# A change to a kernel

A Trainium2 kernel in raw Bass. Each change is traced through the code before it is run; then its result is given, and at the end why.

## The inputs

From the reference program:

~~~python
kernel_name = 'mk_seq_postln_d1_jaxref_r8_343fdb'
_drawn_inputs = setup_inputs
def setup_inputs(seed: int=0):
    np.random.seed(seed)
    _w = jnp.asarray
    def _L0_attn_setup():
        import jax, jax.numpy as jnp
        import numpy as np
        NUM_HEADS = 16
        HIDDEN = 128
        HEAD_DIM = HIDDEN // NUM_HEADS
        B, L = (2, 256)
        key = jax.random.key(seed)
        ks = jax.random.split(key, 5)
        scale = 1.0 / np.sqrt(HIDDEN)
        return {'x': jax.random.normal(ks[0], (B, L, HIDDEN), dtype=jnp.float32), 'Wq': jax.random.normal(ks[1], (HIDDEN, HIDDEN), dtype=jnp.float32) * scale, 'Wk': jax.random.normal(ks[2], (HIDDEN, HIDDEN), dtype=jnp.float32) * scale, 'Wv': jax.random.normal(ks[3], (HIDDEN, HIDDEN), dtype=jnp.float32) * scale, 'Wo': jax.random.normal(ks[4], (HIDDEN, HIDDEN), dtype=jnp.float32) * scale}
    _L0_attn_in = _L0_attn_setup()
    def _L0_ffn_setup():
        import jax, jax.numpy as jnp
        import numpy as np
        B, L, D = (2, 128, 128)
        HID, E, K = (256, 8, 2)
        key = jax.random.key(seed)
        ks = jax.random.split(key, 4)
        std = 0.02
        return {'x': jax.random.normal(ks[0], (B, L, D), dtype=jnp.float32), 'router_scale': jnp.ones((D,), dtype=jnp.float32), 'router_w': jax.random.normal(ks[1], (D, E), dtype=jnp.float32) * std, 'gating_w': jax.random.normal(ks[2], (E, 2, HID, D), dtype=jnp.float32) * std, 'linear_w': jax.random.normal(ks[3], (E, HID, D), dtype=jnp.float32) * std, 'per_expert_scale': jnp.ones((E,), dtype=jnp.float32)}
    _L0_ffn_in = _L0_ffn_setup()
    _d = {'L0_attn_x': _L0_attn_in['x'], 'L0_attn_Wq': _L0_attn_in['Wq'], 'L0_attn_Wk': _L0_attn_in['Wk'], 'L0_attn_Wv': _L0_attn_in['Wv'], 'L0_attn_Wo': _L0_attn_in['Wo'], 'L0_ffn_router_scale': _L0_ffn_in['router_scale'], 'L0_ffn_router_w': _L0_ffn_in['router_w'], 'L0_ffn_gating_w': _L0_ffn_in['gating_w'], 'L0_ffn_linear_w': _L0_ffn_in['linear_w'], 'L0_ffn_per_expert_scale': _L0_ffn_in['per_expert_scale']}
    _x0 = _d['L0_attn_x']
    _d['L0_attn_x'] = jax.random.normal(jax.random.fold_in(jax.random.key(seed), 1), (1, 2048, 128), dtype=_x0.dtype)
    del _x0
    return _d
def setup_inputs(seed=0):
    import zlib
    import numpy as np
    out = dict(_drawn_inputs(seed))
    spreads = {'L0_ffn_router_scale': (1.0, 0.6), 'L0_ffn_per_expert_scale': (1.0, 0.6)}
    factors = {'L0_attn_Wq': 3.459,
     'L0_ffn_router_w': 8.0,
     'L0_ffn_gating_w': 8.0,
     'L0_ffn_linear_w': 8.0}
    for name, (base, spread) in spreads.items():
        noise = np.random.default_rng([zlib.crc32(name.encode()), seed]).standard_normal(out[name].shape)
        drawn = base * np.exp(spread * noise) if base else spread * noise
        out[name] = jnp.asarray(drawn.astype(out[name].dtype))
    for name, factor in factors.items():
        out[name] = (out[name] * factor).astype(out[name].dtype)
    return out
~~~

## The kernel

This version passes the check below. Parts that the changes do not touch are left out, as marked.

~~~python
from contextlib import ExitStack
import concourse.bass as bass
from concourse import mybir
from concourse.alu_op_type import AluOpType as ALU
F32 = mybir.dt.float32
F32R = mybir.dt.float32r
I32 = mybir.dt.int32
U32 = mybir.dt.uint32
ACT = mybir.ActivationFunctionType
AX = mybir.AxisListType
P = 128
D = 128
T = 2048
CHUNKS = T // P
GROUP = 4
GROUPS = CHUNKS // GROUP
PAIR = 2
PAIRS = CHUNKS // PAIR
PE_PAIRS = (2, 4, 6)
POOL_PAIRS = (1, 3, 5, 7)
V_CHUNK = CHUNKS - 2
BATCHES = ((0, 1), (1, 3), (3, 5), (5, 7), (7, 8))
H, HD = 16, 8
HE = HD + 1
KV = H * HE * HD
HEADS = [(0, 6), (6, 12), (12, 16)]
E, K, HID = 8, 2, 256
HB = HID // P
REGION = T + P
SPARE = E * REGION
BUFS = 8
FULL = T * K // P
TILES = FULL + E - 1
ROUNDS, REST = divmod(TILES, BUFS)
NSPARE = TILES - FULL
PADS = E + NSPARE
ROW = D + 2
LN_EPS, RMS_EPS, DEN_MIN = 1e-5, 1e-6, 1e-6
BELOW = -3.0e38
CONST = {}
_at = 0
for _name, _n in (("tri", P), ("stri", P), ("ident", P), ("ones", P), ("block", H * HE), ("desc", GROUP * E),
                  ("tok", K * GROUP), ("ebase", E), ("tile", TILES), ("half", GROUP), ("pad", PADS)):
    CONST[_name] = (_at, _at + _n)
    _at += _n
NCONST = _at
class Steps:
    def __init__(self, eng, sem):
        self.eng, self.sem, self.base, self.n = eng, sem, 0, 0
    def start(self, base):
        self.base, self.n = base, 0
    def ready(self, last=0):
        self.eng.wait_ge(self.sem, self.base + self.n - last)
    def did(self, ins):
        ins.then_inc(self.sem, 1)
        self.n += 1
    def chain(self, ins):
        self.did(ins)
        self.ready()
def build(nc, xT, x, wqkv, wo, rw, rscale, pes, gate_w, lin_w, consts, out):
    zbuf = nc.dram_tensor("zbuf", (SPARE + NSPARE * P, ROW), F32, kind="Internal").ap()
    both = nc.dram_tensor("both", (K * T + PADS * P, D), F32, kind="Internal").ap()
    with ExitStack() as ctx:
        def sb(name, shape, dt=F32):
            return ctx.enter_context(nc.sbuf_tensor(name, shape, dt))
        def bank(name, shape):
            return ctx.enter_context(nc.psum_tensor(name, shape, F32))
        def sem(name):
            return ctx.enter_context(nc.semaphore(name))
        C = sb("C", [P, NCONST])
        def const(name):
            a, b = CONST[name]
            return C[:, a:b]
# ... lines 74 to 108 left out
        ysum = sb("ysum", [P, GROUP])
# ... lines 110 to 119 left out
        R = {n: sb("r_" + n, [P, GROUP, E]) for n in names}
# ... lines 121 to 158 left out
        s1, s2, res = pl[:, :, 0], pl[:, :, 1], pl[:, :, 0]
        fstat = sb("fstat", [P, CHUNKS, 6])
        fmv = sb("fmv", [P, CHUNKS, 2])
        fvar = sb("fvar", [P, CHUNKS])
        frs = sb("frs", [P, CHUNKS])
        fshift = sb("fshift", [P, CHUNKS])
        B = [bank(f"bank{i}", [P, 512]) for i in range(8)]
# ... lines 166 to 170 left out
        inter_ps, rank_ps = B[6][:, 0:H * HE], B[6][:, 256:256 + 2 * GROUP * E]
        y_ps, lg_ps = B[7][:, 0:D], B[7][:, 256:256 + GROUP * E]
        sum_ps = {g: B[i][:, 0:PAIR * D] for i, g in enumerate(PE_PAIRS)}
        gate_ps, zinT_ps, actT_ps, yout_ps = B[0:2], B[2:4], B[4:6], B[6:8]
        w_loaded = sem("w_loaded")
# ... lines 176 to 192 left out
        state_used = sem("state_used")
        inter_done = sem("inter_done")
        state_done = sem("state_done")
        inter_used = sem("inter_used")
        o_done = sem("o_done")
        oTp_done = sem("oTp_done")
        oT_done = sem("oT_done")
        y_done = sem("y_done")
        summed = sem("summed")
        den_done = sem("den_done")
        rden_done = sem("rden_done")
        y_used = sem("y_used")
        negm_done = sem("negm_done")
        ssq_done = sem("ssq_done")
        vare_done = sem("vare_done")
        rstd_done = sem("rstd_done")
        shift_done = sem("shift_done")
        z_done = sem("z_done")
        zsq_done = sem("zsq_done")
        v_z_done = sem("v_z_done")
        v_zsq_done = sem("v_zsq_done")
        zTp_done = sem("zTp_done")
        zT_done = sem("zT_done")
        lg_done = sem("lg_done")
        lgs_done = sem("lgs_done")
        zsqe_done = sem("zsqe_done")
        rrms_done = sem("rrms_done")
        dlog_done = sem("dlog_done")
        elog_done = sem("elog_done")
        ind_done = sem("ind_done")
        rank_done = sem("rank_done")
        rank_used = sem("rank_used")
        y_moved = sem("y_moved")
        rows_done = sem("rows_done")
        route_done = sem("route_done")
        scattered = sem("scattered")
        scattered2 = sem("scattered2")
        z_saved = sem("z_saved")
# ... lines 231 to 246 left out
        placed = [sem(f"placed{j}") for j in range(BUFS)]
        pl_loaded = [sem(f"pl_loaded{g}") for g in range(PAIRS)]
        s1_done = sem("s1_done")
        s1v_done = sem("s1v_done")
        s2_done = sem("s2_done")
        sum_done = sem("sum_done")
        fstat_done = sem("fstat_done")
        fmv_done = sem("fmv_done")
        fvar_done = sem("fvar_done")
        frs_done = sem("frs_done")
        fshift_done = sem("fshift_done")
        res_done = sem("res_done")
        res_v_done = sem("res_v_done")
# ... lines 260 to 263 left out
        def is_last(g):
            return isinstance(g, int) and g == GROUPS - 1
        def has_own(g):
            return isinstance(g, int) and g == GROUPS - 2
        def rows_of(g):
            return rows2 if has_own(g) else rows
        def slot_of(g):
            return slot2 if has_own(g) else slot
        def wait_for_rows(eng, g):
            if not has_own(g):
                eng.wait_ge(scattered, 16 * (K * GROUP * (g - 1 if is_last(g) else g) + 1))
        def total_of(g):
            c = slice(PAIR * g, PAIR * g + PAIR)
            return sum_ps[g].rearrange("p (c d) -> p c d", d=D) if g in PE_PAIRS else s2[:, c, :]
        def exists(g, m):
            return not isinstance(g, int) or 0 <= GROUP * g + m < CHUNKS
        def groups(eng, step, start=lambda g: None):
            for m in range(-2, 2):
                step(0, m, None)
            for m in range(2, 6):
                step(0, m, None)
            with eng.Fori(1, GROUPS - 1) as g:
                start(g)
                for m in range(2, 6):
                    step(g, m, m - 2)
            start(GROUPS - 1)
            for m in range(2, 6):
                step(GROUPS - 1, m, m - 2)
        def at(k):
            return slice(k, k + 1) if isinstance(k, int) else bass.ds(k, 1)
        def after(eng, signal, count):
            if not (isinstance(count, int) and count <= 0):
                eng.wait_ge(signal, count)
        def tiles(eng, *stages):
            def step(k, n, rounds=0):
                for lag, stage in stages:
                    if not isinstance(k, int) or 0 <= k - lag < TILES:
                        stage(k - lag, (n - lag) % BUFS, rounds + (n - lag) // BUFS)
            for k in range(REST):
                step(k, k)
            with eng.Fori(0, ROUNDS) as i:
                for b in range(BUFS):
                    step(BUFS * i + (REST + b), REST + b, i)
            for k in range(TILES, TILES + max(lag for lag, _ in stages)):
                step(k, k)
        block = ctx.enter_context(nc.Block())
        @block.sync
        def _(sp):
# ... lines 312 to 320 left out
            def save_z(g):
                if is_last(g):
                    sp.wait_ge(z_done, GROUP * g + GROUP // 2)
                    sp.wait_ge(v_z_done, GROUP // 2)
                else:
                    sp.wait_ge(z_done, GROUP * g + GROUP)
                sp.dma_start(zall[:, bass.ds(GROUP * g, GROUP), :], zs[:, :, :]).then_inc(z_saved, 16)
            def load(g):
                for j in range(GROUP):
                    n = GROUP * g + j
                    sp.wait_ge(qkv_done, n - GROUP + 1)
                    sp.dma_start(xTs[:, j, :], xT[:, bass.ds(n * P, P)]).then_inc(xT_loaded[j], 16)
                if not isinstance(g, int):
                    save_z(g - 2)
# ... lines 335 to 345 left out
            sp.wait_ge(pads_done, 1)
            end = sp.alloc_register("rows_end")
            for e in range(E):
                sp.reg_load(end, cnt_i[0:1, e:e + 1])
                at = sp.snap(end, min_val=0, max_val=SPARE - P)
                sp.dma_start(zbuf[bass.ds(at, P), :], pads[:, e, :]).then_inc(padded, 16)
            sp.dma_start(zbuf[SPARE:, :].rearrange("(b p) r -> p b r", p=P), pads[:, E:, :]).then_inc(padded, 16)
# ... lines 353 to 358 left out
            sp.wait_ge(padded, 16 * (E + 1))
            sp.wait_ge(scattered, 16 * (K * (CHUNKS - GROUP) + 1))
            sp.wait_ge(scattered2, 16 * K * GROUP)
            for b in range(BUFS):
# ... lines 363 to 366 left out
                    sp.reg_load(row, tile_r[0:1, bass.ds(k, 1)])
                    at = sp.snap(row, min_val=0, max_val=SPARE + (NSPARE - 1) * P)
                    sp.wait_ge(placed[b], 16 * i)
                    sp.dma_start(zin[:, b, :], zbuf[bass.ds(at, P), :]).then_inc(zin_loaded[b], 16)
            for k in range(BUFS * ROUNDS, TILES):
                b = k % BUFS
                sp.reg_load(row, tile_r[0:1, k:k + 1])
                at_row = sp.snap(row, min_val=0, max_val=SPARE + (NSPARE - 1) * P)
                sp.wait_ge(placed[b], 16 * ROUNDS)
                sp.dma_start(zin[:, b, :], zbuf[bass.ds(at_row, P), :]).then_inc(zin_loaded[b], 16)
            for b in range(BUFS):
                sp.wait_ge(placed[b], 16 * (ROUNDS + (b < REST)))
            for g in range(PAIRS):
                a = K * g * PAIR * P
                sp.dma_start(pl[:, g * PAIR:(g + 1) * PAIR, :, :].rearrange("p c k d -> p c (k d)"),
                             both[a:a + K * PAIR * P, :].rearrange("(c p k) d -> p c (k d)", p=P, k=K))\
                  .then_inc(pl_loaded[g], 16)
            for g in range(PAIRS):
                sp.wait_ge(res_done, PAIR * (g + 1) - (g == PAIRS - 1))
                if g == PAIRS - 1:
                    sp.wait_ge(res_v_done, 1)
                sp.dma_start(out[g * PAIR * P:(g + 1) * PAIR * P, :].rearrange("(c p) d -> p c d", p=P),
                             res[:, g * PAIR:(g + 1) * PAIR, :]).then_inc(stored, 16)
            sp.wait_ge(stored, 16 * PAIRS)
        @block.gpsimd
        def _(pool):
            pool.dma_start(w_r0[:, :], rw).then_inc(scattered, 16)
            pool.memset(v1[:, :, :], 1.0).then_inc(pool_set_up, 1)
            pool.memset(pads[:, :, :], 0.0).then_inc(pool_set_up, 1)
            pool.wait_ge(c_loaded, 16)
            pool.wait_ge(pool_set_up, 2)
            pool.tensor_copy(pads[:, :, D + 1].bitcast(I32), const("pad"))\
                .then_inc(pads_done, 1)
            def outer(g, m):
                n, s = GROUP * g + m, m % GROUP
                pool.wait_ge(phi_done, n + 1)
                after(pool, pre_done, 3 * (n - GROUP + 1))
                a = v1[:, s, :].rearrange("p (h e) -> p h e", e=HE).unsqueeze(3).to_broadcast([P, H, HE, HD])
                b = qk[:, s, D:2 * D].rearrange("p (h d) -> p h d", d=HD).unsqueeze(2).to_broadcast([P, H, HE, HD])
                pool.tensor_tensor(kv[:, s, :].rearrange("p (h e d) -> p h e d", e=HE, d=HD), a, b,
                                   ALU.mult).then_inc(kv_done, 1)
            def norm_pow(g):
                pool.wait_ge(vare_done, g + 1)
                pool.tensor_tensor(rstd[:, :], vare[:, :], const("half"), ALU.pow).then_inc(rstd_done, 1)
            def rms_pow(g):
                pool.wait_ge(zsqe_done, g + 1)
                pool.tensor_tensor(rrms[:, :], zsqe[:, :], const("half"), ALU.pow).then_inc(rrms_done, 1)
            def scatter(g, part=range(GROUP), of_rank=range(K)):
                pool.wait_ge(route_done, g + 1)
                for j in part:
                    pool.wait_ge(rows_done, GROUP * g + j + 1)
                    for r in of_rank:
                        c = r * GROUP + j
                        pool.indirect_dma_start(
                            zbuf, bass.IndirectOffsetOnAxis(ap=slot_of(g)[:, c:c + 1].bitcast(U32), axis=0),
                            rows_of(g)[:, j, r, :], None)\
                            .then_inc(scattered2 if has_own(g) else scattered, 16)
            def step(g, m, route):
                if route == 0:
# ... lines 426 to 436 left out
            for m in range(-2, 2):
                step(0, m, None)
            for g in range(GROUPS):
                for m in range(2, 6):
                    step(g, m, m - 2 if g else None)
            last = GROUPS - 1
            norm_pow(last)
            scatter(last - 1, (0,), (0,))
            rms_pow(last)
            scatter(last - 1, (0,), (1,))
            scatter(last - 1, (1, 2, 3))
            scatter(last)
            def place(k, b):
                pool.wait_ge(yout_done, k + 1)
                pool.sem_inc(scatter_go, 1)
                pool.indirect_dma_start(
                    both, bass.IndirectOffsetOnAxis(ap=zin[:, b, D + 1:D + 2].bitcast(U32), axis=0),
                    yout[:, b, :], None).then_inc(placed[b], 16)
            with pool.Fori(0, ROUNDS) as i:
                for b in range(BUFS):
                    place(BUFS * i + b, b)
            for k in range(BUFS * ROUNDS, TILES):
                place(k, k % BUFS)
            def power(n):
                a, b = (PAIR * g for g in BATCHES[n])
                pool.wait_ge(fvar_done, n + 1)
                pool.tensor_tensor(frs[:, a:b], fvar[:, a:b], const("half")[:, 0:b - a], ALU.pow)\
                    .then_inc(frs_done, 1)
            def add(g):
                c = slice(PAIR * g, PAIR * g + PAIR)
                pool.wait_ge(pl_loaded[g], 16)
                pool.tensor_tensor(s1[:, c, :], pl[:, c, 0, :], pl[:, c, 1, :], ALU.add).then_inc(s1_done, 1)
            add(1)
            add(3)
            power(0)
            add(5)
            power(1)
            add(7)
            power(2)
            power(3)
            power(4)
        @block.tensor
        def _(pe):
            def project(g, m):
                n = GROUP * g + m
                pe.wait_ge(xT_loaded[m % GROUP], 16 * (g + m // GROUP + 1))
                after(pe, act_in, 3 * n)
                pe.matmul(qkv_ps[:, 0:3 * D], xTs[:, m % GROUP, :], w_qkv[:, :], start=True, stop=True)\
                  .then_inc(qkv_done, 1)
            def prefix(g, m):
                n, s = GROUP * g + m, m % GROUP
                pe.wait_ge(phi_done, n + 1)
                after(pe, oT_done, n - 1)
                pe.transpose(qT_ps, qk[:, s, 0:D], const("ident")).then_inc(qTp_done, 1)
                pe.wait_ge(kv_done, n + 1)
                for b, (h0, h1) in enumerate(HEADS):
                    after(pe, pre_used, 3 * (n - 1) + b + 1 if not isinstance(g, int) or n else 0)
                    c0, c1 = h0 * HE * HD, h1 * HE * HD
                    pe.matmul(pre_ps[b][:, 0:c1 - c0], const("tri"), kv[:, s, c0:c1], start=True, stop=True)\
                      .then_inc(pre_done, 1)
            def state(g, m):
                n, s = GROUP * g + m, m % GROUP
                pe.wait_ge(state_used, n + 1)
                pe.matmul(state_ps, qk[:, s, D:2 * D], v1[:, s, :], start=False, stop=False,
                          skip_group_check=True).then_inc(state_done, 1)
                pe.wait_ge(qT_done, n + 1)
                after(pe, inter_used, n)
                pe.matmul(inter_ps, qT[:, m % 2, :], state_m[:, m % 2, :], start=True, stop=True)\
                  .then_inc(inter_done, 1)
            def turn_o(g, m):
                n = GROUP * g + m
                pe.wait_ge(o_done, n + 1)
                pe.wait_ge(qT_done, n + 2 if exists(g, m + 1) else CHUNKS)
                pe.transpose(oT_ps, o[:, m % 2, :], const("ident")).then_inc(oTp_done, 1)
            def put_out(g, m):
                n = GROUP * g + m
                after(pe, y_used, n)
                pe.matmul(y_ps, const("ident"), xs[:, at(n), :].rearrange("p c d -> p (c d)"),
                          start=True, stop=False)
                pe.wait_ge(oT_done, n + 1)
                pe.matmul(y_ps, oT[:, m % 2, :], w_o[:, :], start=False, stop=True).then_inc(y_done, 1)
            def turn_z(g):
                pe.wait_ge(z_done, GROUP * g + GROUP)
                for i in range(GROUP):
                    t = pe.transpose(turn_ps[:, i * P:(i + 1) * P], zs[:, i, :], const("ident"))
                t.then_inc(zTp_done, 1)
            def logits(g):
                pe.wait_ge(zT_done, g + 1)
                for i in range(GROUP):
                    t = pe.matmul(lg_ps[:, E * i:E * i + E], zT[:, i, :], w_r[:, :], start=True, stop=True)
                t.then_inc(lg_done, 1)
            def turn_last_z():
                pe.wait_ge(z_done, CHUNKS - GROUP // 2)
                for i in range(GROUP // 2):
                    t = pe.transpose(turn_ps[:, i * P:(i + 1) * P], zs[:, i, :], const("ident"))
                t.then_inc(zTp_done, 1)
                pe.wait_ge(v_z_done, GROUP // 2)
                pe.wait_ge(act_in, 3 * CHUNKS)
                for i in range(GROUP // 2, GROUP):
                    t = pe.transpose(qkv_ps[:, i * P:(i + 1) * P], zs[:, i, :], const("ident"))
                t.then_inc(zTp_done, 1)
            def last_logits():
                for i in range(GROUP):
                    if i % (GROUP // 2) == 0:
                        pe.wait_ge(zT_done, GROUPS + i // (GROUP // 2))
                    t = pe.matmul(lg_ps[:, E * i:E * i + E], zT[:, i, :], w_r[:, :], start=True, stop=True)
                t.then_inc(lg_done, 1)
            def ranks(g):
                pe.wait_ge(ind_done, g + 1)
                flat = R["ind"][:, :, :].rearrange("p c e -> p (c e)")
                n = GROUP * E
                pe.matmul(rank_ps[:, 0:n], const("stri"), flat, start=True, stop=True).then_inc(rank_done, 1)
                pe.matmul(rank_ps[:, n:2 * n], const("ones"), flat, start=True, stop=True).then_inc(rank_done, 1)
            def clear_state():
                pe.wait_ge(c_loaded, 16)
                pe.wait_ge(set_up, 1)
                pe.matmul(state_ps, zero[:, 0:P], zero[:, :], start=True, stop=False, skip_group_check=True)\
                  .then_inc(state_zero, 1)
            pe.wait_ge(w_loaded, 16)
            def step(g, m, route):
                if route == 2:
                    if exists(g, m - 1):
                        prefix(g, m - 1)
                    if exists(g, m + 2):
                        project(g, m + 2)
                    pe.wait_ge(qT_done, GROUP * g + m if exists(g, m - 1) else CHUNKS)
                    turn_z(g - 1)
                    if exists(g, m - 1):
                        state(g, m - 1)
                    pe.wait_ge(y_used, GROUP * g + m - 2 if exists(g, m - 3) else CHUNKS)
                    logits(g - 1)
                    if exists(g, m - 2):
# ... lines 569 to 603 left out
            def look_up(k, b):
                pe.reg_load(expert[b % 4], tile_e[0:1, at(k)])
            def expert_of(b):
                return pe.snap(expert[b % 4], min_val=0, max_val=E - 1)
            def turn_in(k, b, rnd):
                pe.wait_ge(zin_loaded[b], 16 * (rnd + 1))
                pe.transpose(zinT_ps[b % 2][:, 0:P], zin[:, b, 0:D], const("ident")).then_inc(zinTp_done, 1)
            def gates(k, b, rnd):
                e = expert_of(b)
                hi, lo = w_hi[:, bass.ds(e, 1), :], w_lo[:, bass.ds(e, 1), :]
                hi, lo = (w.rearrange("p e h -> p (e h)") for w in (hi, lo))
                pe.wait_ge(zin_lo_done, k + 1)
                g = gate_ps[b % 2][:, :]
                pe.matmul(g, zin_hi[:, b % 2, :], hi, start=True, stop=False)
                pe.matmul(g, zin_hi[:, b % 2, :], lo, start=False, stop=False)
                pe.matmul(g, zin_lo[:, b % 2, :], hi, start=False, stop=True).then_inc(gate_done, 1)
                if not isinstance(k, int) or k + 1 < TILES:
                    look_up(k + 1, b + 1)
            def output(k, b, rnd):
                e = expert_of(b)
                pe.wait_ge(actT_done, k + 1)
                for h in range(HB):
                    mm = pe.matmul(yout_ps[b % 2][:, 0:D], actT[:, b % 2, h, :],
                                   w_l[:, bass.ds(e * (HB * D) + h * D, D)], start=(h == 0), stop=(h == HB - 1))
                mm.then_inc(yp_done, 1)
            def turn_act(k, b, rnd):
                pe.wait_ge(act_done, k + 1)
                for h in range(HB):
                    mm = pe.transpose(actT_ps[b % 2][:, h * P:(h + 1) * P], act[:, b % 2, h * P:(h + 1) * P],
                                      const("ident"))
                mm.then_inc(actTp_done, 1)
# ... lines 635 to 641 left out
            pe.wait_ge(yout_done, TILES)
            for g in PE_PAIRS:
                c = slice(PAIR * g, PAIR * g + PAIR)
                pe.matmul(sum_ps[g], const("ident"), zall[:, c, :].rearrange("p c d -> p (c d)"),
                          start=True, stop=False)
            for g in PE_PAIRS:
                c = slice(PAIR * g, PAIR * g + PAIR)
                pe.wait_ge(pl_loaded[g], 16)
                pe.matmul(sum_ps[g], const("ident"), pl[:, c, 0, :], start=False, stop=False)
                pe.matmul(sum_ps[g], const("ident"), pl[:, c, 1, :], start=False, stop=True).then_inc(sum_done, 1)
        @block.scalar
        def _(ac):
            def inputs(g, m):
                n = GROUP * g + m
                ac.wait_ge(qkv_done, n + 1)
                after(ac, phi_done, n - 1)
                ac.activation(eqk[:, m % 2, :], qkv_ps[:, 0:2 * D], ACT.Exp).then_inc(act_in, 1)
                ac.activation(rqk[:, m % 2, :], qkv_ps[:, 0:2 * D], ACT.Relu).then_inc(act_in, 1)
                after(ac, state_done, n - GROUP + 1)
                after(ac, kv_done, n - GROUP + 1)
                ac.activation(v1[:, m % GROUP, :].rearrange("p (h e) -> p h e", e=HE)[:, :, 0:HD],
                              qkv_ps[:, 2 * D:3 * D].rearrange("p (h d) -> p h d", d=HD),
                              ACT.Copy).then_inc(act_in, 1)
            def copy_qT(g, m):
                n = GROUP * g + m
                ac.wait_ge(qTp_done, n + 1)
                after(ac, inter_done, n - 1)
                ac.copy(qT[:, m % 2, :], qT_ps).then_inc(qT_done, 1)
            def copy_oT(g, m):
                n = GROUP * g + m
                ac.wait_ge(oTp_done, n + 1)
                after(ac, y_done, n - 1)
                ac.copy(oT[:, m % 2, :], oT_ps).then_inc(oT_done, 1)
            def copy_y(g, m, aside):
                n, s = GROUP * g + m, m % GROUP
                ac.wait_ge(y_done, n + 1)
                after(ac, negm_done, g + m // GROUP)
                ac.activation(y[:, GROUP if aside else s, :], y_ps, ACT.Identity, accum_out=ysum[:, s:s + 1]).then_inc(y_used, 1)
            def spread(g, chunks=range(GROUP)):
                ac.wait_ge(negm_done, g + 2 if is_last(g) and GROUP - 1 in chunks else g + 1)
                after(ac, y_moved, g)
                for i in chunks:
                    after(ac, ssq_done, GROUP * g + i)
                    ac.activation(junk[:, 0, :], y[:, i, :], ACT.Square, bias=negm[:, i:i + 1],
                                  accum_out=ssq[:, i:i + 1]).then_inc(ssq_done, 1)
            def normalise(g, chunks=range(GROUP)):
                ac.wait_ge(shift_done, g + 1)
                ac.wait_ge(rstd_done, g + 1)
                after(ac, rows_done, GROUP * g)
                ac.wait_ge(z_saved, 16 * (g + 1))
                for i in chunks:
                    ac.activation(zs[:, i, :], y[:, i, :], ACT.Identity, bias=shift[:, i:i + 1],
                                  scale=rstd[:, i:i + 1]).then_inc(z_done, 1)
            def move_y(g):
                ac.wait_ge(z_done, GROUP * g + GROUP)
                ac.wait_ge(y_used, GROUP * g + GROUP + 1)
                ac.copy(y[:, 0, :], y[:, GROUP, :]).then_inc(y_moved, 1)
            def squares(g, chunks=range(GROUP)):
                for i in chunks:
                    ac.wait_ge(z_done, GROUP * g + i + 1)
                    after(ac, zsq_done, GROUP * g + i)
                    ac.activation(junk[:, 1, :], zs[:, i, :], ACT.Square,
                                  accum_out=zsq[:, i:i + 1]).then_inc(zsq_done, 1)
            def copy_zT(g):
                ac.wait_ge(zTp_done, g + 1)
                ac.copy(zT[:, :, :].rearrange("p c t -> p (c t)"), turn_ps[:, :]).then_inc(zT_done, 1)
            def copy_last_zT():
                for half, turned in enumerate((turn_ps, qkv_ps)):
                    chunks = slice(half * GROUP // 2, (half + 1) * GROUP // 2)
                    ac.wait_ge(zTp_done, GROUPS + half)
                    ac.copy(zT[:, chunks, :].rearrange("p c t -> p (c t)"),
                            turned[:, chunks.start * P:chunks.stop * P]).then_inc(zT_done, 1)
            def copy_logits(g):
                ac.wait_ge(lg_done, g + 1)
                ac.copy(lgs[:, :, :].rearrange("p c e -> p (c e)"), lg_ps).then_inc(lgs_done, 1)
            def fill_rows(g):
                if is_last(g):
                    ac.wait_ge(v_z_done, GROUP // 2)
                wait_for_rows(ac, g)
                for i in range(GROUP):
                    ac.activation(rows_of(g)[:, i, :, 0:D], zs[:, i, :].unsqueeze(1).to_broadcast([P, K, D]),
                                  ACT.Copy).then_inc(rows_done, 1)
            def exp_logits(g):
                ac.wait_ge(dlog_done, g + 1)
                ac.activation(R["elog"][:, :, :], R["dlog"][:, :, :], ACT.Exp).then_inc(elog_done, 1)
            def split_weights(i):
                ac.wait_ge(wg_loaded[i], 16)
                for e in range(i * E // GROUP, (i + 1) * E // GROUP):
                    ac.copy(w_hi[:, e, :], w_g[:, e, :]).then_inc(w_hi_done, 1)
            ac.preload_act_table_set("exp_and_others")
            ac.wait_ge(pool_set_up, 1)
            def step(g, m, route):
# ... lines 734 to 772 left out
                if route == 3:
                    if is_last(g):
                        spread(g, (3,))
                    else:
                        fill_rows(g - 1)
                if isinstance(g, int) and g == 0 and m >= 2:
# ... lines 779 to 782 left out
            normalise(last, ahead)
            squares(last, ahead)
            copy_last_zT()
            copy_logits(last)
            exp_logits(last)
            ac.preload_act_table_set("gelu_apprx_tanh_and_others")
            fill_rows(last)
            def split_zin(k, b, rnd):
                ac.wait_ge(zinTp_done, k + 1)
                ac.copy(zin_hi[:, b % 2, :], zinT_ps[b % 2][:, 0:P]).then_inc(zin_hi_done, 1)
            def gelu_gate(k, b, rnd):
                ac.wait_ge(gate_done, k + 1)
                ac.activation(gelu[:, b % 2, :], gate_ps[b % 2][:, 0:HID], ACT.Gelu_apprx_tanh).then_inc(gelu_done, 1)
            def copy_actT(k, b, rnd):
                ac.wait_ge(actTp_done, k + 1)
                ac.copy(actT[:, b % 2, :, :].rearrange("p h t -> p (h t)"), actT_ps[b % 2][:, 0:HID])\
                  .then_inc(actT_done, 1)
            tiles(ac, (0, split_zin), (1, gelu_gate), (2, copy_actT))
            for n, (first, end) in enumerate(BATCHES):
                ac.wait_ge(fshift_done, n + 1)
                ac.wait_ge(frs_done, n + 1)
                for g in range(first, end):
                    for j in range(PAIR):
                        i = PAIR * g + j
                        if i != V_CHUNK:
                            ac.activation(res[:, i, :], total_of(g)[:, j, :], ACT.Identity, bias=fshift[:, i:i + 1],
                                          scale=frs[:, i:i + 1]).then_inc(res_done, 1)
        @block.vector
        def _(ve):
            st = Steps(ve, dve_steps)
            ve.memset(zero[:, :], 0.0).then_inc(set_up, 1)
            ve.wait_ge(c_loaded, 16)
            ve.tensor_copy(tok[:, :], const("tok")).then_inc(set_up, 1)
            ve.wait_ge(wr_loaded, 32)
            ve.wait_ge(scattered, 16)
            ve.wait_ge(z_saved, 16)
            ve.tensor_scalar(w_r[:, :], w_r0[:, :], w_rs[:, 0:1], None, ALU.mult).then_inc(set_up, 1)
            st.chain(ve.tensor_copy(base[:, 0, :], const("ebase")))
            lead = st.n
            def heads(t, n=H):
                return t.rearrange("p (h e) -> p h e", e=HE)
            def features(g, m):
                n, s = GROUP * g + m, m % GROUP
                ve.wait_ge(act_in, 3 * (n + 1))
                after(ve, state_done, n - GROUP + 1)
                after(ve, kv_done, n - GROUP + 1)
                ve.scalar_tensor_tensor(out=qk[:, s, :], in0=eqk[:, m % 2, :], scalar=1.0, in1=rqk[:, m % 2, :],
                                        op0=ALU.min, op1=ALU.add).then_inc(phi_done, 1)
            def mask_state(g, m):
                n = GROUP * g + m
                if isinstance(g, int) and n < 1:
                    ve.wait_ge(state_zero, 1)
                else:
                    ve.wait_ge(state_done, n)
                after(ve, inter_done, n - 1)
                ve.tensor_tensor(state_m[:, m % 2, :], state_ps, const("block"), ALU.mult).then_inc(state_used, 1)
            def attend(g, m, between):
                n, s = GROUP * g + m, m % GROUP
                q = qk[:, s, 0:D].rearrange("p (h d) -> p h d", d=HD)
                for b, (h0, h1) in enumerate(HEADS):
                    ve.wait_ge(pre_done, 3 * n + b + 1)
                    if b == 0:
# ... lines 845 to 847 left out
                    ve.tensor_tensor(
                        prod[:, h0 * HE * HD:h1 * HE * HD].rearrange("p (h e d) -> p h e d", e=HE, d=HD),
                        pre_ps[b][:, 0:cols].rearrange("p (h e d) -> p h e d", e=HE, d=HD),
                        q[:, h0:h1, :].unsqueeze(2).to_broadcast([P, nh, HE, HD]), ALU.mult).then_inc(pre_used, 1)
                    between(b)
                ve.wait_ge(pre_used, 3 * (n + 1))
# ... lines 854 to 867 left out
                ve.wait_ge(inter_used, n + 1)
                ve.tensor_scalar(den[:, :], heads(num2[:, :])[:, :, HD], DEN_MIN, None, ALU.max).then_inc(den_done, 1)
                between(6)
                ve.wait_ge(den_done, n + 1)
# ... lines 872 to 875 left out
                ve.tensor_tensor(o[:, m % 2, :].rearrange("p (h d) -> p h d", d=HD), heads(num2[:, :])[:, :, 0:HD],
                                 rden[:, :].unsqueeze(2).to_broadcast([P, H, HD]), ALU.mult).then_inc(o_done, 1)
                between(8)
            def by_token(t):
                return t.unsqueeze(2).to_broadcast([P, GROUP, E])
            def by_rank(t):
                return t.unsqueeze(1).to_broadcast([P, K, GROUP, E])
            def tt(out, a, b, op, last=0):
                st.ready(last)
                st.did(ve.tensor_tensor(out, a, b, op))
            def ts(out, a, s1, s2, op0, op1=None, last=0):
                st.ready(last)
                st.did(ve.tensor_scalar(out, a, s1, s2, op0) if op1 is None else
                       ve.tensor_scalar(out, a, s1, s2, op0, op1))
            def reduce(out, a, op, last=0):
                st.ready(last)
                st.did(ve.tensor_reduce(out, a, AX.X, op))
            def inverse(out, a, last=0):
                st.ready(last)
                st.did(ve.reciprocal(out, a))
            def copy(out, a, last=0):
                st.ready(last)
                st.did(ve.tensor_copy(out, a))
            desc = const("desc").rearrange("p (c e) -> p c e", e=E)
            A = {n: t[:, :, :] for n, t in R.items()} | {n: t[:, :] for n, t in R1.items()}
            rank_of, tot_of = rank[:, 0], rank[:, 1]
            def mean(g, a, b):
                ve.wait_ge(y_used, GROUP * g + b)
                ve.tensor_scalar(negm[:, a:b], ysum[:, a:b], -1.0 / D, None, ALU.mult).then_inc(negm_done, 1)
            def mean_and_variance(g, i):
                if i == 1:
                    mean(g, 0, GROUP)
                if i == 4:
                    ve.wait_ge(ssq_done, GROUP * g + GROUP)
                    ve.tensor_scalar(vare[:, :], ssq[:, :], 1.0 / D, LN_EPS, ALU.mult, ALU.add)\
                      .then_inc(vare_done, 1)
                if i == 8:
                    ve.wait_ge(rstd_done, g + 1)
                    ve.wait_ge(negm_done, g + 2 if is_last(g) else g + 1)
                    ve.tensor_tensor(shift[:, :], negm[:, :], rstd[:, :], ALU.mult).then_inc(shift_done, 1)
            def choose(g, i):
                if i == 1:
# ... lines 918 to 920 left out
                    else:
                        ve.wait_ge(zsq_done, GROUP * g + GROUP)
                    ve.tensor_scalar(zsqe[:, :], zsq[:, :], D * RMS_EPS, None, ALU.add).then_inc(zsqe_done, 1)
                if i == 3:
                    ve.wait_ge(lgs_done, g + 1)
# ... lines 926 to 993 left out
            def normalise_behind():
                ve.wait_ge(shift_done, GROUPS)
                ve.wait_ge(rows_done, CHUNKS - GROUP)
                ve.wait_ge(z_saved, 16 * GROUPS)
                for i in behind:
                    ve.tensor_scalar(zs[:, i, :], y[:, i, :], rstd[:, i:i + 1], shift[:, i:i + 1], ALU.mult,
                                     ALU.add).then_inc(v_z_done, 1)
            def squares_behind():
                for i in behind:
                    ve.wait_ge(v_z_done, i - GROUP // 2 + 1)
                    if i > GROUP // 2:
                        ve.wait_ge(v_zsq_done, i - GROUP // 2)
                    ve.scalar_tensor_tensor(out=junk[:, 0, :], in0=zs[:, i, :], scalar=1.0, in1=zs[:, i, :],
                                            op0=ALU.mult, op1=ALU.mult,
                                            accum_out=zsq[:, i:i + 1]).then_inc(v_zsq_done, 1)
            parts = (mean_and_variance, lambda g, i: None, choose, weigh_and_place)
            def step(g, m, route):
                def between(i):
                    if route == 2 and i == 5 and is_last(g):
                        mean(g, 0, GROUP - 1)
                    if route is not None:
                        parts[route](g - 1, i)
# ... lines 1016 to 1033 left out
            ROUTE_STEPS = 12 + 21
# ... lines 1035 to 1052 left out
            for by, nxt in ((1, cumA), (2, cumB), (4, cumC)):
                st.did(ve.tensor_copy(nxt[:, 0:by], cum[:, 0:by]))
                st.chain(ve.tensor_tensor(nxt[:, by:E], cum[:, by:E], cum[:, 0:E - by], ALU.add))
                cum = nxt
            st.chain(ve.tensor_scalar(skip[:, :], ntile[:, :], float(-P), float(REGION), ALU.mult, ALU.add))
            a, b = CONST["tile"]
            num_t = C[0:1, a:b]
            tt(past[:, :, :], cum[0:1, :].unsqueeze(1).to_broadcast([1, TILES, E]),
               num_t.unsqueeze(2).to_broadcast([1, TILES, E]), ALU.is_le)
            st.ready()
            tt(pskip[:, :, :], past[:, :, :], skip[0:1, :].unsqueeze(1).to_broadcast([1, TILES, E]), ALU.mult)
            st.ready()
            st.chain(ve.tensor_reduce(te_f[:, :], past[:, :, :], AX.X, ALU.add))
            st.chain(ve.tensor_reduce(tr_f[:, :], pskip[:, :, :], AX.X, ALU.add))
            st.chain(ve.tensor_scalar(te_g[:, :], te_f[:, :], float(E - 1), None, ALU.min))
            st.chain(ve.tensor_copy(tile_e[:, :], te_g[:, :]))
            st.chain(ve.scalar_tensor_tensor(out=tr_g[:, :], in0=num_t, scalar=float(P), in1=tr_f[:, :],
                                             op0=ALU.mult, op1=ALU.add))
            ve.tensor_copy(tile_r[:, :], tr_g[:, :]).then_inc(table_done, 1)
            ve.wait_ge(table_done, 1)
# ... lines 1073 to 1076 left out
            def rest_zin(k, b, rnd):
                ve.wait_ge(zin_hi_done, k + 1)
                ve.tensor_tensor(zin_lo[:, b % 2, :], zinT_ps[b % 2][:, 0:P], zin_hi[:, b % 2, :].bitcast(F32),
                                 ALU.subtract).then_inc(zin_lo_done, 1)
            def activate(k, b, rnd):
                ve.wait_ge(gelu_done, k + 1)
                ve.scalar_tensor_tensor(out=act[:, b % 2, :], in0=gelu[:, b % 2, :], scalar=zin[:, b, D:D + 1],
                                        in1=gate_ps[b % 2][:, HID:2 * HID], op0=ALU.mult, op1=ALU.mult)\
                  .then_inc(act_done, 1)
            def take(k, b, rnd):
                ve.wait_ge(yp_done, k + 1)
                ve.tensor_copy(yout[:, b, :], yout_ps[b % 2][:, 0:D]).then_inc(yout_done, 1)
            tiles(ve, (0, rest_zin), (3, take), (1, activate))
            ve.wait_ge(z_saved, 16 * (GROUPS + 1))
            def total(g):
                c = slice(PAIR * g, PAIR * g + PAIR)
                if g in POOL_PAIRS:
                    ve.wait_ge(s1_done, POOL_PAIRS.index(g) + 1)
                else:
                    ve.wait_ge(pl_loaded[g], 16)
                    ve.tensor_tensor(s1[:, c, :], pl[:, c, 0, :], pl[:, c, 1, :], ALU.add).then_inc(s1v_done, 1)
                    ve.wait_ge(s1v_done, 1)
                ve.tensor_tensor(s2[:, c, :], s1[:, c, :], zall[:, c, :], ALU.add).then_inc(s2_done, 1)
            def statistics(g):
                if g in PE_PAIRS:
                    ve.wait_ge(sum_done, PE_PAIRS.index(g) + 1)
                else:
                    ve.wait_ge(s2_done, sum(h not in PE_PAIRS for h in range(g + 1)))
                for j in range(PAIR):
                    ve.bn_stats(fstat[:, PAIR * g + j, :], total_of(g)[:, j, :]).then_inc(fstat_done, 1)
            def aggregate(g):
                ve.wait_ge(fstat_done, PAIR * (g + 1))
                for i in range(PAIR * g, PAIR * g + PAIR):
                    ve.bn_aggr(fmv[:, i, :], fstat[:, i, :]).then_inc(fmv_done, 1)
            def variances(n):
                a, b = (PAIR * g for g in BATCHES[n])
                ve.wait_ge(fmv_done, b)
                ve.tensor_scalar(fvar[:, a:b], fmv[:, a:b, 1], LN_EPS, None, ALU.add).then_inc(fvar_done, 1)
            def shifts(n):
                a, b = (PAIR * g for g in BATCHES[n])
                ve.wait_ge(frs_done, n + 1)
                ve.scalar_tensor_tensor(out=fshift[:, a:b], in0=fmv[:, a:b, 0], scalar=-1.0, in1=frs[:, a:b],
                                        op0=ALU.mult, op1=ALU.mult).then_inc(fshift_done, 1)
            ends = [end for _, end in BATCHES]
            for g in range(PAIRS + 1):
                if g < PAIRS and g not in PE_PAIRS:
                    total(g)
                if g:
                    aggregate(g - 1)
                if g < PAIRS:
                    statistics(g)
                if g in ends:
                    variances(ends.index(g))
                if g - 1 in ends:
                    shifts(ends.index(g - 1))
            for n in range(len(ends)):
                if ends[n] + 1 > PAIRS:
                    shifts(n)
            ve.wait_ge(fshift_done, len(BATCHES))
            ve.tensor_scalar(res[:, V_CHUNK, :], s2[:, V_CHUNK, :], frs[:, V_CHUNK:V_CHUNK + 1],
                             fshift[:, V_CHUNK:V_CHUNK + 1], ALU.mult, ALU.add).then_inc(res_v_done, 1)
def constants():
    import numpy as np
    c = np.zeros((P, NCONST), np.float32)
    i = np.arange(P)
    def put(name, v):
        a, b = CONST[name]
        c[:, a:b] = v
    put("tri", i[:, None] <= i[None, :])
    put("stri", i[:, None] < i[None, :])
    put("ident", np.eye(P))
    put("ones", 1.0)
    put("block", (i[:, None] // HD) == (np.arange(H * HE)[None, :] // HE))
    put("desc", np.tile(E - np.arange(E), GROUP)[None, :])
    put("tok", K * i[:, None] + (np.arange(K)[:, None] + K * P * np.arange(GROUP)[None, :]).reshape(1, -1))
    put("ebase", (np.arange(E) * REGION)[None, :])
    put("tile", np.arange(TILES)[None, :])
    put("half", -0.5)
    put("pad", K * T + i[:, None] + P * np.arange(PADS)[None, :])
    return c
def kernel(**inputs):
# ... lines 1158 to 1177 left out
    args = [nc.dram_tensor("in_" + k, v.shape, F32, kind="ExternalInput").ap() for k, v in arrays.items()]
    out = nc.dram_tensor("out_0", (T, D), F32, kind="ExternalOutput").ap()
# ... lines 1180 to 1183 left out
~~~

## The check

Each version is built for the chip and then run in the instruction-level simulator with its race detector on. The run must end, and the outputs must be finite and agree with the reference within bounds. A version can fail by a data race, a semaphore race, a deadlock, NaN or inf, wrong values, a read of memory that it has not written, or a refusal by the build. The simulator fills memory that was never written with NaN and refuses most reads of bytes that still belong to an earlier tile. The race detector takes semaphore waits and drains, with what follows from them, as order. Queue order serves between TensorE's matmuls and transposes, except in the row-tile case below; on another engine it does not order a compute instruction's write after an earlier compute instruction's read, whatever the distance. It also counts as data races, when nothing orders them, two engines on one PSUM bank and 32-partition quadrant, reads included; two matmuls from different row tiles of one tiling mode into one bank and quadrant; and two Pool instructions in which different Q7 cores both read or both write the same 16 partitions, the cores being counted from each operand's start partition. A wait on an engine's compute instruction covers its earlier compute instructions. Most reads of SBUF or PSUM bytes last written under another tensor's name are refused, padding included.

## Change 1, to the kernel above

~~~diff
--- before.py
+++ after.py
@@ -16,10 +16,9 @@
 GROUPS = CHUNKS // GROUP
 PAIR = 2
 PAIRS = CHUNKS // PAIR
-PE_PAIRS = (2, 4, 6)
-POOL_PAIRS = (1, 3, 5, 7)
-V_CHUNK = CHUNKS - 2
-BATCHES = ((0, 1), (1, 3), (3, 5), (5, 7), (7, 8))
+PE_PAIRS = (3, 5, 6, 7)
+POOL_PAIRS = (1, 2, 4)
+V_PAIR = PAIRS - 1
 H, HD = 16, 8
 HE = HD + 1
 KV = H * HE * HD
@@ -208,8 +207,8 @@
         rstd_done = sem("rstd_done")
         shift_done = sem("shift_done")
         z_done = sem("z_done")
+        v_z_done = sem("v_z_done")
         zsq_done = sem("zsq_done")
-        v_z_done = sem("v_z_done")
         v_zsq_done = sem("v_zsq_done")
         zTp_done = sem("zTp_done")
         zT_done = sem("zT_done")
@@ -382,9 +381,10 @@
                              both[a:a + K * PAIR * P, :].rearrange("(c p k) d -> p c (k d)", p=P, k=K))\
                   .then_inc(pl_loaded[g], 16)
             for g in range(PAIRS):
-                sp.wait_ge(res_done, PAIR * (g + 1) - (g == PAIRS - 1))
-                if g == PAIRS - 1:
-                    sp.wait_ge(res_v_done, 1)
+                if g == V_PAIR:
+                    sp.wait_ge(res_v_done, PAIR)
+                else:
+                    sp.wait_ge(res_done, PAIR * (g + 1))
                 sp.dma_start(out[g * PAIR * P:(g + 1) * PAIR * P, :].rearrange("(c p) d -> p c d", p=P),
                              res[:, g * PAIR:(g + 1) * PAIR, :]).then_inc(stored, 16)
             sp.wait_ge(stored, 16 * PAIRS)
@@ -457,24 +457,19 @@
                     place(BUFS * i + b, b)
             for k in range(BUFS * ROUNDS, TILES):
                 place(k, k % BUFS)
-            def power(n):
-                a, b = (PAIR * g for g in BATCHES[n])
-                pool.wait_ge(fvar_done, n + 1)
-                pool.tensor_tensor(frs[:, a:b], fvar[:, a:b], const("half")[:, 0:b - a], ALU.pow)\
-                    .then_inc(frs_done, 1)
+            def power(g):
+                c = slice(PAIR * g, PAIR * g + PAIR)
+                pool.wait_ge(fvar_done, g + 1)
+                pool.tensor_tensor(frs[:, c], fvar[:, c], const("half")[:, 0:PAIR], ALU.pow).then_inc(frs_done, 1)
             def add(g):
                 c = slice(PAIR * g, PAIR * g + PAIR)
                 pool.wait_ge(pl_loaded[g], 16)
                 pool.tensor_tensor(s1[:, c, :], pl[:, c, 0, :], pl[:, c, 1, :], ALU.add).then_inc(s1_done, 1)
-            add(1)
-            add(3)
-            power(0)
-            add(5)
-            power(1)
-            add(7)
-            power(2)
-            power(3)
-            power(4)
+            for g in range(PAIRS + 2):
+                if g in POOL_PAIRS:
+                    add(g)
+                if g >= 2:
+                    power(g - 2)
         @block.tensor
         def _(pe):
             def project(g, m):
@@ -676,7 +671,8 @@
                 n, s = GROUP * g + m, m % GROUP
                 ac.wait_ge(y_done, n + 1)
                 after(ac, negm_done, g + m // GROUP)
-                ac.activation(y[:, GROUP if aside else s, :], y_ps, ACT.Identity, accum_out=ysum[:, s:s + 1]).then_inc(y_used, 1)
+                ac.activation(y[:, GROUP if aside else s, :], y_ps, ACT.Identity,
+                              accum_out=ysum[:, s:s + 1]).then_inc(y_used, 1)
             def spread(g, chunks=range(GROUP)):
                 ac.wait_ge(negm_done, g + 2 if is_last(g) and GROUP - 1 in chunks else g + 1)
                 after(ac, y_moved, g)
@@ -798,15 +794,13 @@
                 ac.copy(actT[:, b % 2, :, :].rearrange("p h t -> p (h t)"), actT_ps[b % 2][:, 0:HID])\
                   .then_inc(actT_done, 1)
             tiles(ac, (0, split_zin), (1, gelu_gate), (2, copy_actT))
-            for n, (first, end) in enumerate(BATCHES):
-                ac.wait_ge(fshift_done, n + 1)
-                ac.wait_ge(frs_done, n + 1)
-                for g in range(first, end):
-                    for j in range(PAIR):
-                        i = PAIR * g + j
-                        if i != V_CHUNK:
-                            ac.activation(res[:, i, :], total_of(g)[:, j, :], ACT.Identity, bias=fshift[:, i:i + 1],
-                                          scale=frs[:, i:i + 1]).then_inc(res_done, 1)
+            for g in range(V_PAIR):
+                ac.wait_ge(fshift_done, g + 1)
+                ac.wait_ge(frs_done, g + 1)
+                for j in range(PAIR):
+                    i = PAIR * g + j
+                    ac.activation(res[:, i, :], total_of(g)[:, j, :], ACT.Identity, bias=fshift[:, i:i + 1],
+                                  scale=frs[:, i:i + 1]).then_inc(res_done, 1)
         @block.vector
         def _(ve):
             st = Steps(ve, dve_steps)
@@ -1095,7 +1089,7 @@
                 else:
                     ve.wait_ge(pl_loaded[g], 16)
                     ve.tensor_tensor(s1[:, c, :], pl[:, c, 0, :], pl[:, c, 1, :], ALU.add).then_inc(s1v_done, 1)
-                    ve.wait_ge(s1v_done, 1)
+                    ve.wait_ge(s1v_done, sum(h not in PE_PAIRS + POOL_PAIRS for h in range(g + 1)))
                 ve.tensor_tensor(s2[:, c, :], s1[:, c, :], zall[:, c, :], ALU.add).then_inc(s2_done, 1)
             def statistics(g):
                 if g in PE_PAIRS:
@@ -1108,33 +1102,31 @@
                 ve.wait_ge(fstat_done, PAIR * (g + 1))
                 for i in range(PAIR * g, PAIR * g + PAIR):
                     ve.bn_aggr(fmv[:, i, :], fstat[:, i, :]).then_inc(fmv_done, 1)
-            def variances(n):
-                a, b = (PAIR * g for g in BATCHES[n])
-                ve.wait_ge(fmv_done, b)
-                ve.tensor_scalar(fvar[:, a:b], fmv[:, a:b, 1], LN_EPS, None, ALU.add).then_inc(fvar_done, 1)
-            def shifts(n):
-                a, b = (PAIR * g for g in BATCHES[n])
-                ve.wait_ge(frs_done, n + 1)
-                ve.scalar_tensor_tensor(out=fshift[:, a:b], in0=fmv[:, a:b, 0], scalar=-1.0, in1=frs[:, a:b],
+            def variances(g):
+                c = slice(PAIR * g, PAIR * g + PAIR)
+                ve.wait_ge(fmv_done, PAIR * (g + 1))
+                ve.tensor_scalar(fvar[:, c], fmv[:, c, 1], LN_EPS, None, ALU.add).then_inc(fvar_done, 1)
+            def shifts(g):
+                c = slice(PAIR * g, PAIR * g + PAIR)
+                ve.wait_ge(frs_done, g + 1)
+                ve.scalar_tensor_tensor(out=fshift[:, c], in0=fmv[:, c, 0], scalar=-1.0, in1=frs[:, c],
                                         op0=ALU.mult, op1=ALU.mult).then_inc(fshift_done, 1)
-            ends = [end for _, end in BATCHES]
-            for g in range(PAIRS + 1):
+            for g in range(PAIRS + 2):
                 if g < PAIRS and g not in PE_PAIRS:
                     total(g)
-                if g:
+                if 1 <= g <= PAIRS:
                     aggregate(g - 1)
                 if g < PAIRS:
                     statistics(g)
-                if g in ends:
-                    variances(ends.index(g))
-                if g - 1 in ends:
-                    shifts(ends.index(g - 1))
-            for n in range(len(ends)):
-                if ends[n] + 1 > PAIRS:
-                    shifts(n)
-            ve.wait_ge(fshift_done, len(BATCHES))
-            ve.tensor_scalar(res[:, V_CHUNK, :], s2[:, V_CHUNK, :], frs[:, V_CHUNK:V_CHUNK + 1],
-                             fshift[:, V_CHUNK:V_CHUNK + 1], ALU.mult, ALU.add).then_inc(res_v_done, 1)
+                if 1 <= g <= PAIRS:
+                    variances(g - 1)
+                if g >= 2:
+                    shifts(g - 2)
+            ve.wait_ge(fshift_done, PAIRS)
+            for j in range(PAIR):
+                i = PAIR * V_PAIR + j
+                ve.tensor_scalar(res[:, i, :], total_of(V_PAIR)[:, j, :], frs[:, i:i + 1], fshift[:, i:i + 1],
+                                 ALU.mult, ALU.add).then_inc(res_v_done, 1)
 def constants():
     import numpy as np
     c = np.zeros((P, NCONST), np.float32)
~~~

### Trace

1. The hunks, in order.
   - Constants: `PE_PAIRS` becomes (3,5,6,7), `POOL_PAIRS` becomes (1,2,4). `V_PAIR = 7` replaces `V_CHUNK`, and `BATCHES` goes. `sum_ps` changes with it.
   - Semaphore list: `v_z_done` is declared one line earlier.
   - SP: the output stores wait on `res_v_done` 2 for pair 7, else on `res_done`.
   - Pool: `power` is per pair, and `add`/`power` are interleaved in a loop (`s1`, `frs`, `s1_done`, `frs_done`).
   - ACT `copy_y`: a line break only.
   - ACT tail: `res` for pairs 0 to 6, one `fshift_done`/`frs_done` wait per pair.
   - DVE `total`: the `s1v_done` target becomes a sum.
   - DVE tail: variances and shifts per pair, loop to `PAIRS + 2`, both chunks of pair 7 written by DVE.

2. PSUM banks. `sum_ps = {g: B[i][:, 0:PAIR * D] ...}` gives pair 3 bank 0, pair 5 bank 1, pair 6 bank 2, pair 7 bank 3. Each slice is 256 fp32, 1 KiB of a 2 KiB bank. Bank 3 is newly used for sums and is also `zinT_ps[1]`. Can a late reader of bank 3 meet the new `start=True` matmul? `TILES` is 32+7=39, so the last odd tile is 37. Its readers are `split_zin(37)` on ACT and `rest_zin(37)` on DVE. `rest_zin` waits `zin_hi_done`, and DVE issues it before `take(38)`. PE runs `pe.wait_ge(yout_done, TILES)` = 39 first, so DVE's earlier instructions are covered, and ACT's through them. `gelu_gate` and `activate` on banks 0 and 1 are covered through `act_done`, `actT_done` and `yp_done` the same way.

3. Accumulation. PE opens four groups, one per bank, with `start=True`, then adds both `pl` halves with `start=False`. The Trainium skill says a first matmul clears written-bits over its own 2 KiB bank and no other, so four open groups in four banks do not disturb each other. Closed.

4. `zall` for pair 7 on PE. Chunks 14 and 15 are newly read there. `save_z(GROUPS-1)` moves chunks 12 to 15 in one DMA with one completion. Pair 6 (chunks 12 and 13), which PE read before, comes from that same DMA, so any wait ordering chunk 12 waits for the full count and lands chunks 14 and 15 too. The lines just before this PE tail are left out and the wait itself is not visible; the passing version's read of pair 6 needs it, and the diff removes nothing there. Before that, `save_z` waits `v_z_done` for DVE's half of `zs`. Pairs 3 and 5 are from earlier groups' saves, on the same counter.

5. Aliasing. `s1, s2, res = pl[:, :, 0], pl[:, :, 1], pl[:, :, 0]`, so results overwrite loaded rows, all under the name `pl`. For pair 7, DVE writes `res` over `pl[...,0]` that PE reads. DVE's `statistics(7)` waits `sum_done` at index 3+1 = 4, after PE's last matmul. For pairs 3, 5 and 6, ACT writes after `fshift_done` 4, 6, 7, which DVE reaches after `sum_done` 1, 2, 3. For pairs 1, 2 and 4, Pool adds in place; DVE writes `s2` over the second half only after `s1_done` 1, 2, 3, so Pool's read is finished. ACT's later `res` write over `s1` follows DVE's read of it: `statistics` waits `s2_done`, and the shift comes after.

6. Pair 0 and counts. The only pair outside both lists is 0, so `s1v_done` target is 1, met by its own increment. `s2_done` targets: g=0 gives 1, g=1 gives 2, g=2 gives 3, g=4 gives 4, matching the order of the four totals.

7. Could Pool and DVE wait on each other? Pool order is add1, add2, power0, power1, add4, power2, power3, and so on to power7.
   - DVE g=0: total(0), statistics(0).
   - g=1: total(1) needs `s1_done` 1; aggregate(0) needs `fstat_done` 2; variances(0) brings `fvar_done` to 1.
   - g=2: total(2) needs `s1_done` 2, and add2 precedes power0. variances(1) brings `fvar_done` to 2, then shifts(0) needs `frs_done` 1, which power0 gives.
   - g=3: statistics(3) needs `sum_done` 1, variances(2), shifts(1) needs `frs_done` 2 from power1, whose `fvar_done` 2 is already there.
   - g=4: total(4) needs `s1_done` 3; add4 sits behind power1, already served. shifts(2) needs power2 with `fvar_done` 3.
   - g=8: aggregate(7), variances(7) after `fmv_done` 16, shifts(6).
   - g=9: shifts(7) needs `frs_done` 8 from power7 with `fvar_done` 8.
   No cycle. Total `fshift_done` is 8, as the final `ve.wait_ge(fshift_done, PAIRS)` asks.

8. Same-engine hazards on DVE. The skill warns that back-to-back DVE ops do not make a read-after-write safe. `aggregate(g)` waits `fstat_done`, `variances(g)` waits `fmv_done`, and shifts read `fmv` under that earlier wait and `frs` under `frs_done`. The final ops read `fshift` after `fshift_done` 8. All slices of `fstat`, `fmv`, `fvar`, `frs`, `fshift` are written once per pair, so no overwrite meets an earlier read.

9. Pool operands. `const("half")[:, 0:PAIR]` is 2 of 4 columns; `frs[:, c]` and `fvar[:, c]` are [128,2]. All are SBUF, from partition 0, so each Q7 core stays on its own partitions. Pool touches no PSUM; its `add` pairs have PSUM totals nowhere.

10. The new DVE read of PSUM. `ve.tensor_scalar(res[:, i, :], total_of(V_PAIR)[:, j, :], ...)` takes one PSUM tensor input, bank 3, with two SBUF pointer scalars of one dtype. That is legal. Does ACT touch bank 3 then? ACT stops at `range(V_PAIR)`, so its banks are 0 to 2. For those, DVE's `bn_stats` reads finish before `fshift_done` reaches g+1. PE's later matmuls go to other banks than the one DVE reads.

11. Stores. ACT gives 14 `res_done` increments; SP asks 2, 4, up to 14 for g=0 to 6, then `res_v_done` 2 for g=7. DVE gives exactly two. `stored` reaches 128. Every semaphore here has one incrementing engine. The declaration swap changes no use.

12. Values. Pair 7 uses the same formula, x·rstd − mean·rstd, over PE's sum of `zall` and both `pl` halves. The remaining left-out lines are outside the hunks.

13. Forecast: no step finds an unordered access, an unmet count or an illegal operand. The riskiest new access is the sum into bank 3 and its reuse by DVE, closed by `pe.wait_ge(yout_done, TILES)` before and by `sum_done` 4 after. The residual doubt is the unseen wait for `zall`, shared with pair 6. A pass is expected.

Verdict before the run: it passes the check (chance of passing: 93 in 100).

### Result

The version passed the check.

## Why change 1 passed

A near version failed with a data race:

~~~text
PsumBankConflict: PSUM bank conflict (core 0): Activation READ(bank2) and the earlier DVE READ(bank2) both use PSUM bank 2, partitions 0-31, and nothing orders them: the earlier instruction is DVE instruction #533 and engine Activation is only synchronized with DVE instructions through #532.
[cut]
~~~

From that version to this one (the hunks that bear on the fault; 3 others are left out):

~~~diff
--- before.py
+++ after.py
@@ -17,7 +17,7 @@
 PAIR = 2
 PAIRS = CHUNKS // PAIR
-PE_PAIRS = (3, 5, 7)
-POOL_PAIRS = (1, 2, 4, 6)
-V_CHUNK = CHUNKS - 2
+PE_PAIRS = (3, 5, 6, 7)
+POOL_PAIRS = (1, 2, 4)
+V_PAIR = PAIRS - 1
 H, HD = 16, 8
 HE = HD + 1
@@ -382,7 +382,8 @@
                   .then_inc(pl_loaded[g], 16)
             for g in range(PAIRS):
-                sp.wait_ge(res_done, PAIR * (g + 1) - (g == PAIRS - 1))
-                if g == PAIRS - 1:
-                    sp.wait_ge(res_v_done, 1)
+                if g == V_PAIR:
+                    sp.wait_ge(res_v_done, PAIR)
+                else:
+                    sp.wait_ge(res_done, PAIR * (g + 1))
                 sp.dma_start(out[g * PAIR * P:(g + 1) * PAIR * P, :].rearrange("(c p) d -> p c d", p=P),
                              res[:, g * PAIR:(g + 1) * PAIR, :]).then_inc(stored, 16)
@@ -793,12 +795,11 @@
                   .then_inc(actT_done, 1)
             tiles(ac, (0, split_zin), (1, gelu_gate), (2, copy_actT))
-            for g in range(PAIRS):
+            for g in range(V_PAIR):
                 ac.wait_ge(fshift_done, g + 1)
                 ac.wait_ge(frs_done, g + 1)
                 for j in range(PAIR):
                     i = PAIR * g + j
-                    if i != V_CHUNK:
-                        ac.activation(res[:, i, :], total_of(g)[:, j, :], ACT.Identity, bias=fshift[:, i:i + 1],
-                                      scale=frs[:, i:i + 1]).then_inc(res_done, 1)
+                    ac.activation(res[:, i, :], total_of(g)[:, j, :], ACT.Identity, bias=fshift[:, i:i + 1],
+                                  scale=frs[:, i:i + 1]).then_inc(res_done, 1)
         @block.vector
         def _(ve):
@@ -1120,9 +1121,11 @@
                 if 1 <= g <= PAIRS:
                     variances(g - 1)
-                if g >= 3:
-                    shifts(g - 3)
+                if g >= 2:
+                    shifts(g - 2)
             ve.wait_ge(fshift_done, PAIRS)
-            ve.tensor_scalar(res[:, V_CHUNK, :], total_of(PAIRS - 1)[:, 0, :], frs[:, V_CHUNK:V_CHUNK + 1],
-                             fshift[:, V_CHUNK:V_CHUNK + 1], ALU.mult, ALU.add).then_inc(res_v_done, 1)
+            for j in range(PAIR):
+                i = PAIR * V_PAIR + j
+                ve.tensor_scalar(res[:, i, :], total_of(V_PAIR)[:, j, :], frs[:, i:i + 1], fshift[:, i:i + 1],
+                                 ALU.mult, ALU.add).then_inc(res_v_done, 1)
 def constants():
     import numpy as np
~~~

The easiest place to break is pair 7's final write. Its total now lies in PSUM: `PE_PAIRS = (3, 5, 6, 7)` puts it in bank 3. `for g in range(V_PAIR):` stops ACT at pair 6, and DVE alone computes both chunks through `total_of(V_PAIR)[:, j, :]`. For banks 0 to 2, `fshift_done` at g+1 comes after DVE's `bn_stats` reads, so ACT reads them later.

In the near version `PE_PAIRS = (3, 5, 7)` put pair 7 in bank 2. DVE read chunk 14 there with `total_of(PAIRS - 1)[:, 0, :]`, while ACT, skipping only `V_CHUNK`, read chunk 15. Both needed only `fshift_done` 8 and `frs_done` 8. The message names ACT and DVE reads of bank 2: #533 is likely that `tensor_scalar`, and #532 the last `shifts`.

The rule is the check's: two engines on one bank and quadrant, reads included. The Trainium skill's PSUM page gives the same as a hardware error. The kernel before change 1 also split pair 7, but read it from `s2` in SBUF, since 7 was not in `PE_PAIRS`.

The trace in hindsight. The forecast was right. Step 10 decided it: ACT stops at `range(V_PAIR)`, so its final reads use banks 0 to 2, and DVE's earlier reads of those are ordered by `fshift_done`. Step 13 ranked the handover of bank 3 from the tile loop as the riskiest access; the near version's message points instead to the ACT and DVE pairing that step 10 closed. Steps 4 and 13 left a doubt on the unprinted wait for `zall` ahead of PE's sums; the pass settles it for the simulator. Step 7's hand run of Pool and DVE, ending at `frs_done` 8, agrees with the run having ended.

To carry over. When a sum moves from SBUF to PSUM, check which engines read each bank in the final writes; two engines taking different chunks of one bank need an order, even if both only read.
